# Causal attention output split into two half-sums over four 32-partition PSUM strips, with two merged stores and a deferred add

A Trainium2 kernel in raw Bass, reviewed for correctness before it was run.

## The reference

~~~python
import numpy as np
import jax
import jax.numpy as jnp
def _softmax(x, axis=-1):
    return jax.nn.softmax(x, axis=axis)
def _gelu(x):
    return jax.nn.gelu(x, approximate=True)
def _silu(x):
    return jax.nn.silu(x)
def _sigmoid(x):
    return jax.nn.sigmoid(x)
def _layernorm(x, axis=-1, eps=1e-05):
    m = jnp.mean(x, axis=axis, keepdims=True)
    v = jnp.var(x, axis=axis, keepdims=True)
    return (x - m) / jnp.sqrt(v + eps)
def _scatter_add(tgt, idx, src, axis=0):
    return tgt.at[idx].add(src)
def _segment_sum(src, seg, n):
    return jax.ops.segment_sum(src, seg, n)
kernel_name = 'mk_prb_d1_jaxref_r4_5be171'
def setup_inputs(seed: int=0):
    np.random.seed(seed)
    _w = jnp.asarray
    def _L0_attn_setup():
        import jax, jax.numpy as jnp
        import numpy as np
        D_MODEL = 256
        NUM_HEADS = 16
        D_K = D_MODEL // NUM_HEADS
        BATCH, SEQ = (2, 512)
        key = jax.random.key(seed)
        k = jax.random.split(key, 5)
        std = np.sqrt(2.0 / (D_MODEL + D_MODEL)).astype(np.float32)
        return {'x': jax.random.normal(k[0], (BATCH, SEQ, D_MODEL), dtype=jnp.float32), 'WQ': jax.random.normal(k[1], (D_MODEL, D_MODEL), dtype=jnp.float32) * std, 'WK': jax.random.normal(k[2], (D_MODEL, D_MODEL), dtype=jnp.float32) * std, 'WV': jax.random.normal(k[3], (D_MODEL, D_MODEL), dtype=jnp.float32) * std, 'WO': jax.random.normal(k[4], (D_MODEL, D_MODEL), dtype=jnp.float32) * std}
    _L0_attn_in = _L0_attn_setup()
    def _L0_ffn_setup():
        import jax, jax.numpy as jnp
        import numpy as np
        D, H, P, E, K, F = (256, 16, 64, 8, 2, 1024)
        B, S = (2, 512)
        NROT = 32
        BASE = 10000.0
        EPS = 1e-05
        def _ln(x, g, b):
            m = jnp.mean(x, -1, keepdims=True)
            v = jnp.mean(jnp.square(x - m), -1, keepdims=True)
            return (x - m) * jax.lax.rsqrt(v + EPS) * g + b
        def _rope(x):
            xr, xp = (x[..., :NROT], x[..., NROT:])
            half = NROT // 2
            inv = BASE ** (-jnp.arange(half, dtype=jnp.float32) / half)
            ang = jnp.arange(x.shape[2], dtype=jnp.float32)[:, None] * inv[None, :]
            cos, sin = (jnp.cos(ang), jnp.sin(ang))
            x1, x2 = (xr[..., :half], xr[..., half:])
            xr = jnp.concatenate([x1 * cos - x2 * sin, x1 * sin + x2 * cos], -1)
            return jnp.concatenate([xr, xp], -1)
        def _gate(x, Wsel):
            s = jax.nn.sigmoid(jnp.einsum('bsd,hed->bhse', x, Wsel))
            _, idx = jax.lax.top_k(s, K)
            mask = jax.nn.one_hot(idx, E, dtype=s.dtype).sum(-2)
            return s * mask
        def _moe_attn(x, Wq, Wk, Wv, Wo, Wsel_v, Wsel_o):
            q = _rope(jnp.einsum('bsd,hdp->bhsp', x, Wq))
            k = _rope(jnp.einsum('bsd,hdp->bhsp', x, Wk))
            gv = _gate(x, Wsel_v)
            v = jnp.einsum('bsd,bhse,hedp->bhsp', x, gv, Wv)
            att = jax.nn.softmax(jnp.einsum('bhsp,bhtp->bhst', q, k) / np.sqrt(P), axis=-1)
            o = jnp.einsum('bhst,bhtp->bhsp', att, v)
            go = _gate(x, Wsel_o)
            return jnp.einsum('bhsp,bhse,hepd->bsd', o, go, Wo)
        key = jax.random.key(seed)
        ks = jax.random.split(key, 10)
        f = lambda k, sh: jax.random.normal(k, sh, jnp.float32) * 0.02
        return dict(src=jax.random.normal(ks[0], (B, S, D), jnp.float32), Wq=f(ks[1], (H, D, P)), Wk=f(ks[2], (H, D, P)), Wv=f(ks[3], (H, E, D, P)), Wo=f(ks[4], (H, E, P, D)), Wsel_v=f(ks[5], (H, E, D)), Wsel_o=f(ks[6], (H, E, D)), ln1_g=jnp.ones(D, jnp.float32), ln1_b=jnp.zeros(D, jnp.float32), ln2_g=jnp.ones(D, jnp.float32), ln2_b=jnp.zeros(D, jnp.float32), W1=f(ks[7], (D, F)), b1=jnp.zeros(F, jnp.float32), W2=f(ks[8], (F, D)), b2=jnp.zeros(D, jnp.float32))
    _L0_ffn_in = _L0_ffn_setup()
    _d = {'L0_attn_x': _L0_attn_in['x'], 'L0_attn_WQ': _L0_attn_in['WQ'], 'L0_attn_WK': _L0_attn_in['WK'], 'L0_attn_WV': _L0_attn_in['WV'], 'L0_attn_WO': _L0_attn_in['WO'], 'L0_ffn_Wq': _L0_ffn_in['Wq'], 'L0_ffn_Wk': _L0_ffn_in['Wk'], 'L0_ffn_Wv': _L0_ffn_in['Wv'], 'L0_ffn_Wo': _L0_ffn_in['Wo'], 'L0_ffn_Wsel_v': _L0_ffn_in['Wsel_v'], 'L0_ffn_Wsel_o': _L0_ffn_in['Wsel_o'], 'L0_ffn_ln1_g': _L0_ffn_in['ln1_g'], 'L0_ffn_ln1_b': _L0_ffn_in['ln1_b'], 'L0_ffn_ln2_g': _L0_ffn_in['ln2_g'], 'L0_ffn_ln2_b': _L0_ffn_in['ln2_b'], 'L0_ffn_W1': _L0_ffn_in['W1'], 'L0_ffn_b1': _L0_ffn_in['b1'], 'L0_ffn_W2': _L0_ffn_in['W2'], 'L0_ffn_b2': _L0_ffn_in['b2']}
    _x0 = _d['L0_attn_x']
    _d['L0_attn_x'] = jax.random.normal(jax.random.fold_in(jax.random.key(seed), 1), (8, 512, 256), dtype=_x0.dtype)
    del _x0
    return _d
def reference(L0_attn_x, L0_attn_WQ, L0_attn_WK, L0_attn_WV, L0_attn_WO, L0_ffn_Wq, L0_ffn_Wk, L0_ffn_Wv, L0_ffn_Wo, L0_ffn_Wsel_v, L0_ffn_Wsel_o, L0_ffn_ln1_g, L0_ffn_ln1_b, L0_ffn_ln2_g, L0_ffn_ln2_b, L0_ffn_W1, L0_ffn_b1, L0_ffn_W2, L0_ffn_b2):
    def _L0_attn_ref(x, WQ, WK, WV, WO):
        import jax, jax.numpy as jnp
        import numpy as np
        D_MODEL = 256
        NUM_HEADS = 16
        D_K = D_MODEL // NUM_HEADS
        BATCH, SEQ = (2, 512)
        B, S, E = x.shape
        mask = jnp.where(jnp.triu(jnp.ones((S, S), dtype=bool), k=1), -jnp.inf, 0.0).astype(x.dtype)
        def heads(W):
            return (x @ W).reshape(B, S, NUM_HEADS, D_K).transpose(0, 2, 1, 3)
        Q, K, V = (heads(WQ), heads(WK), heads(WV))
        score = jnp.einsum('bhqd,bhkd->bhqk', Q, K) / jnp.sqrt(jnp.asarray(D_K, x.dtype))
        score = score + mask
        score = score - jnp.max(score, axis=-1, keepdims=True)
        score = jnp.exp(score)
        score = score / jnp.sum(score, axis=-1, keepdims=True)
        out = jnp.einsum('bhqk,bhkd->bhqd', score, V)
        out = out.transpose(0, 2, 1, 3).reshape(B, S, E)
        return out @ WO
    def _L0_ffn_ref(src, Wq, Wk, Wv, Wo, Wsel_v, Wsel_o, ln1_g, ln1_b, ln2_g, ln2_b, W1, b1, W2, b2):
        import jax, jax.numpy as jnp
        import numpy as np
        D, H, P, E, K, F = (256, 16, 64, 8, 2, 1024)
        B, S = (2, 512)
        NROT = 32
        BASE = 10000.0
        EPS = 1e-05
        def _ln(x, g, b):
            m = jnp.mean(x, -1, keepdims=True)
            v = jnp.mean(jnp.square(x - m), -1, keepdims=True)
            return (x - m) * jax.lax.rsqrt(v + EPS) * g + b
        def _rope(x):
            xr, xp = (x[..., :NROT], x[..., NROT:])
            half = NROT // 2
            inv = BASE ** (-jnp.arange(half, dtype=jnp.float32) / half)
            ang = jnp.arange(x.shape[2], dtype=jnp.float32)[:, None] * inv[None, :]
            cos, sin = (jnp.cos(ang), jnp.sin(ang))
            x1, x2 = (xr[..., :half], xr[..., half:])
            xr = jnp.concatenate([x1 * cos - x2 * sin, x1 * sin + x2 * cos], -1)
            return jnp.concatenate([xr, xp], -1)
        def _gate(x, Wsel):
            s = jax.nn.sigmoid(jnp.einsum('bsd,hed->bhse', x, Wsel))
            _, idx = jax.lax.top_k(s, K)
            mask = jax.nn.one_hot(idx, E, dtype=s.dtype).sum(-2)
            return s * mask
        def _moe_attn(x, Wq, Wk, Wv, Wo, Wsel_v, Wsel_o):
            q = _rope(jnp.einsum('bsd,hdp->bhsp', x, Wq))
            k = _rope(jnp.einsum('bsd,hdp->bhsp', x, Wk))
            gv = _gate(x, Wsel_v)
            v = jnp.einsum('bsd,bhse,hedp->bhsp', x, gv, Wv)
            att = jax.nn.softmax(jnp.einsum('bhsp,bhtp->bhst', q, k) / np.sqrt(P), axis=-1)
            o = jnp.einsum('bhst,bhtp->bhsp', att, v)
            go = _gate(x, Wsel_o)
            return jnp.einsum('bhsp,bhse,hepd->bsd', o, go, Wo)
        src2 = _moe_attn(src, Wq, Wk, Wv, Wo, Wsel_v, Wsel_o)
        src = src + src2
        src = _ln(src, ln1_g, ln1_b)
        src2 = jax.nn.relu(src @ W1 + b1) @ W2 + b2
        src = src + src2
        return _ln(src, ln2_g, ln2_b)
    x = L0_attn_x
    xn = _layernorm(x, axis=-1)
    x = x + _L0_attn_ref(xn, L0_attn_WQ, L0_attn_WK, L0_attn_WV, L0_attn_WO) + _L0_ffn_ref(xn, L0_ffn_Wq, L0_ffn_Wk, L0_ffn_Wv, L0_ffn_Wo, L0_ffn_Wsel_v, L0_ffn_Wsel_o, L0_ffn_ln1_g, L0_ffn_ln1_b, L0_ffn_ln2_g, L0_ffn_ln2_b, L0_ffn_W1, L0_ffn_b1, L0_ffn_W2, L0_ffn_b2)
    return x
_drawn_inputs = setup_inputs
def setup_inputs(seed=0):
    import zlib
    import numpy as np
    out = dict(_drawn_inputs(seed))
    spreads = {'L0_ffn_ln1_g': (1.0, 0.2),
     'L0_ffn_ln1_b': (0.0, 0.1),
     'L0_ffn_ln2_g': (1.0, 0.2),
     'L0_ffn_ln2_b': (0.0, 0.1),
     'L0_ffn_b1': (0.0, 0.4),
     'L0_ffn_b2': (0.0, 0.1)}
    factors = {'L0_ffn_Wq': 8.0,
     'L0_ffn_Wk': 8.0,
     'L0_ffn_Wv': 8.0,
     'L0_ffn_Wo': 8.0,
     'L0_ffn_Wsel_v': 8.0,
     'L0_ffn_Wsel_o': 8.0}
    for name, (base, spread) in spreads.items():
        noise = np.random.default_rng([zlib.crc32(name.encode()), seed]).standard_normal(out[name].shape)
        drawn = base * np.exp(spread * noise) if base else spread * noise
        out[name] = jnp.asarray(drawn.astype(out[name].dtype))
    for name, factor in factors.items():
        out[name] = (out[name] * factor).astype(out[name].dtype)
    return out
~~~

## The kernel before

This version passed the check below.

Parts that the change does not touch are left out, as marked.

~~~python
from contextlib import ExitStack
import concourse.bass as bass
from concourse import mybir
B, S, D = 8, 512, 256
H = 16
CA = D // H
P, E = 64, 8
F = 1024
NROT = 32
HALF = NROT // 2
EPS = 1e-5
NP = 128
TT = S // NP
KC = D // NP
FC = F // NP
HP = H // 2
NQK = 4 * P
NA = 6 * CA
NPROJ = NQK + NA
STK = 6 * CA
STRIP = 2 * CA
BIG = 1e30
SIG_ONE = 17.4
PAIRS = B * HP
SLOTS = 8
UNITS = 2 * SLOTS
PRO, FIRST, INNER, LAST, TAIL = range(5)
BEHIND = ("R", "AT", "AC", "ON", "U", "UH", "UL", "J", "YA")
AHEAD = ("P", "V", "QK", "ST", "QH", "QL", "SO", "RP", "RS", "PA", "PB", "VN", "SQ", "SK")
PE_FILL = [[("R", 0), ("AT", 0), ("AC", 0)],
# ... lines 31 to 37 left out
ACT_FILL = [[("AT", 0), ("AC", 0)],
# ... lines 39 to 45 left out
DVE_FILL = [[("ON", 0), ("U", 0)],
# ... lines 47 to 53 left out
POOL_FILL = [[],
# ... lines 55 to 61 left out
V_ORDER = [(0, 0), (0, 1), (1, 0), (1, 1), (0, 2), (0, 3), (1, 2), (1, 3)]
# ... lines 63 to 72 left out
W_JOBS = {k: [j for j in fills(k, PE_FILL) if j[0] in ("AT", "AC", "P", "V", "QK")] for k in range(5)}
NW = len(W_JOBS[INNER])
W_BASE = {PRO: 0, FIRST: len(W_JOBS[PRO]), INNER: len(W_JOBS[PRO]) + len(W_JOBS[FIRST]) - NW}
# ... lines 76 to 89 left out
T_JOBS = {(k, i): t_jobs(k, i) for k in range(5) for i in range(2)}
NT = [len(T_JOBS[INNER, i]) for i in range(2)]
T_BASE = {}
for i in range(2):
    T_BASE[PRO, i] = 0
    T_BASE[FIRST, i] = len(T_JOBS[PRO, i])
    T_BASE[INNER, i] = T_BASE[LAST, i] = T_BASE[FIRST, i] + len(T_JOBS[FIRST, i]) - NT[i]
    T_BASE[TAIL, i] = T_BASE[LAST, i] + len(T_JOBS[LAST, i])
def t_at(kind, it, bank, job):
    return it * NT[bank] + T_BASE[kind, bank] + T_JOBS[kind, bank].index(job)
def build(nc, x, wqk, wv, wo, wsel, w_out, w1, w2, b1, rows, ident, ident_h, mask, rope, rank, out):
    f32, bf16, f32r = mybir.dt.float32, mybir.dt.bfloat16, mybir.dt.float32r
    ALU, ACT, AX = mybir.AluOpType, mybir.ActivationFunctionType, mybir.AxisListType
    x_v = x.rearrange("b (t p) d -> b p t d", p=NP)
    out_v = out.rearrange("b (t p) d -> b p t d", p=NP)
    xs_d = nc.dram_tensor("xs_d", (B, 2, NP, S * KC), f32).ap()
    gv_d = nc.dram_tensor("gv_d", (HP, B, NP, TT * 2 * E), f32).ap()
    go_d = nc.dram_tensor("go_d", (B, HP, 2, E, S), f32).ap()
    a_d = nc.dram_tensor("a_d", (B, HP, 2, CA, S), f32).ap()
    den_d = nc.dram_tensor("den_d", (B, HP, 2, S), f32).ap()
    rden_d = nc.dram_tensor("rden_d", (B, H, S), f32).ap()
    with ExitStack() as ctx:
        def sb(name, shape, dt=f32):
            return ctx.enter_context(nc.sbuf_tensor(name, shape, dt))
        def sem(name):
            return ctx.enter_context(nc.semaphore(name))
        ident_sb = sb("ident_sb", [NP, NP])
        ident_hb = sb("ident_hb", [NP, NP], bf16)
        mask_sb = sb("mask_sb", [NP, NP], bf16)
        rope_sb = sb("rope_sb", [NP, 2, TT, HALF])
        rank_sb = sb("rank_sb", [NP, E])
        b1_sb = sb("b1_sb", [NP, FC])
        zero_hb = sb("zero_hb", [NP, S], bf16)
        primer = sb("primer", [1, 8])
        wq_st = sb("wq_st", [NP, KC * NPROJ])
# ... lines 125 to 145 left out
        v_next = sb("v_next", [NP, TT, 2, P])
        v_sb = sb("v_sb", [NP, TT, 2, P])
        va_next = sb("va_next", [NP, TT, 2, CA])
        va = sb("va", [NP, TT, 2, STRIP])
        nmax = sb("nmax", [NP, UNITS])
        den = sb("den", [NP, TT, 2])
        rden = sb("rden", [NP, TT, 2])
        rden_w = sb("rden_w", [NP, TT, 2, P])
        probs = sb("probs", [NP, 2, 2, S])
        pt_e = sb("pt_e", [NP, 2, TT, S])
        pt_c = sb("pt_c", [NP, 2, TT, S])
        oo = sb("oo", [NP, 2, S])
        uf = sb("uf", [NP, 2, S])
        u_h = sb("u_h", [NP, 2, S], f32r)
        u_l = sb("u_l", [NP, 2, S], f32r)
        a_out = sb("a_out", [2 * STRIP, S])
        stats = sb("stats", [NP, TT, 6])
        mv = sb("mv", [NP, TT, 2])
        var = sb("var", [NP, TT])
        root = sb("root", [NP, TT])
        rstd = sb("rstd", [NP, TT])
        best = sb("best", [NP, TT, 2 * H])
        rest = rot[:, 0].rearrange("q t g c -> q g t c")
        pe8 = pt_e[:].rearrange("q j t s -> q (j t) s")
        pc8 = pt_c[:].rearrange("q j t s -> q (j t) s")
        def rows_view(ap):
            return ap.rearrange("q a (c n) -> q (a c) n", n=D)
        x_sb = [rows_view(pc8[:, 2 * i:2 * i + 2]) for i in range(2)]
        xn = [rows_view(pc8[:, 4 + 2 * i:6 + 2 * i]) for i in range(2)]
        logit = [rows_view(go[:, 2 * i:2 * i + 2]) for i in range(2)]
        sig, level = rows_view(go[:, 4:6]), rows_view(go[:, 6:8])
        pick, two = rows_view(pe8[:, 0:2]), rows_view(pe8[:, 2:4])
        gv_out = pe8[:, 4].rearrange("q (p t n) -> q p t n", p=HP, t=TT)
        go_out = pe8[:, 5].rearrange("q (t n) -> q t n", t=TT)
        goT_out = pe8[:, 6]
        wsel_sb = vm[:, 0].rearrange("q (k n) -> q k n", k=KC)
        w1_sb = go[:, 0:4].rearrange("q (k a) s -> q k (a s)", k=KC)
        w2_sb = go[:, 4:8].rearrange("q a (c n) -> q (a c) n", n=D)
        hT = pe8
        x_c = x_sb
        s1 = [rows_view(probs[:, 0]), rows_view(pc8[:, 4:6])]
        s1T = probs[:, 1]
        acc = rows_view(pc8[:, 6:8])
        aT = uf
        rden_b = oo
        rows_sb = raw[:].rearrange("q t n -> q (t n)")[:, 0:5 * D].rearrange("q (r n) -> q r n", n=D)
        w_out_sb = vm[:, 0].rearrange("q (k n) -> q k n", k=KC)
        fin = st[:, 0].rearrange("q (t n) -> q t n", t=TT)
        den_all, rden_all = st[:, 1, 0:S], st[:, 1, S:2 * S]
        bank = [ctx.enter_context(nc.psum_tensor(f"bank{i}", [NP, S], f32)) for i in range(8)]
        ybank = bank[0:2]
        sbank = bank[2:4]
        tbank = bank[4:6]
        wbank = bank[6:8]
        consts_in = sem("consts_in")
        zeroed = sem("zeroed")
        xa_in = [sem("xa_in0"), sem("xa_in1")]
        wq_in = sem("wq_in")
        st_in = [sem("st_in0"), sem("st_in1")]
        wsplit_step = sem("wsplit_step")
        wq_split = sem("wq_split")
        wv_split = [sem("wv_split0"), sem("wv_split1")]
        wo_split = [sem("wo_split0"), sem("wo_split1")]
        norm_step = sem("norm_step")
# ... lines 210 to 268 left out
        def _(sp):
# ... lines 270 to 272 left out
            def load_wq(p):
                sp.dma_start(wq_st[:], wqk[bass.ds(p, 1)].rearrange("o q c -> (o q) c")).then_inc(wq_in, 16)
            def load_wv(p, j):
                sp.dma_start(st[:, j], wv[bass.ds(p, 1), :, j].rearrange("o q c -> (o q) c")).then_inc(st_in[j], 16)
            def load_wo(p, j):
                sp.dma_start(st[:, j], wo[bass.ds(p, 1), :, j].rearrange("o q c -> (o q) c")).then_inc(st_in[j], 16)
            def load_x_rows(b):
                sp.dma_start(x_sb[b % 2], x_v[b]).then_inc(xa_in[b % 2], 16)
# ... lines 281 to 303 left out
            store_gates(B - 1)
            sp.wait_ge(xs_out, 16 * B)
            sp.wait_ge(gv_stored, 16 * B)
            sp.wait_ge(go_stored, 16 * B)
            def load_x(b, half):
                sp.dma_start(xx.bitcast(f32)[:, half].rearrange("q l k c -> q (l k c)"), xs_d[bass.ds(b, 1), half].rearrange("o q c -> (o q) c")).then_inc(x_in[half], 16)
            def load_gv(p, b):
                sp.dma_start(gv[:].rearrange("q t j e -> q (t j e)"), gv_d[bass.ds(p, 1), bass.ds(b, 1)].rearrange("o r q c -> (o r q) c")).then_inc(gv_in, 16)
            def load_go(p, b, half):
                es = slice(half * E // 2, (half + 1) * E // 2)
                for j in range(2):
                    sp.dma_start(go[j * P:(j + 1) * P, es, :], go_d[bass.ds(b, 1), bass.ds(p, 1), j, es, :].rearrange("o r e s -> (o r) e s").to_broadcast([P, E // 2, S])).then_inc(go_in[half], 16)
            def store_a(p, b, kind, it):
                at, prior, _ = w_at(kind, it, ("AC", 0))
                sp.wait_ge(w_free[at], prior + 1)
                for j in range(2):
                    sp.dma_start(a_d[bass.ds(b, 1), bass.ds(p, 1), j].rearrange("o r c s -> (o r c) s"), a_out[j * STRIP:j * STRIP + CA, :]).then_inc(a_stored, 16)
                    sp.dma_start(den_d[bass.ds(b, 1), bass.ds(p, 1), j].rearrange("o r s -> (o r) s"), a_out[j * STRIP + CA:j * STRIP + CA + 1, :]).then_inc(a_stored, 16)
            def v_full(kind, it, i):
                sp.wait_ge(w_full, w_at(kind, it, ("V", i))[2] + 1)
            def v_gated(kind, it):
                at, prior, _ = w_at(kind, it, ("V", 7))
                sp.wait_ge(w_free[at], prior + 1)
            def body(p, b, kind, before=None, after=None, weights=False, more=False):
                it = p * B + b
                if weights:
                    sp.wait_ge(wq_split, p + 1)
                    load_wq(p + 1)
                    for j in range(2):
                        sp.wait_ge(wo_split[j], p + 1)
                        load_wv(p + 1, j)
                if before is not None:
                    store_a(*before, kind, it)
# ... lines 337 to 371 left out
                body(p, 0, INNER, before=(p - 1, B - 1), after=(p, 2))
                middle(p)
                ends(p)
            body(HP - 1, 0, INNER, before=(HP - 2, B - 1), after=(HP - 1, 2))
            middle(HP - 1)
            body(HP - 1, B - 2, INNER, before=(HP - 1, B - 3))
            body(HP - 1, B - 1, LAST, before=(HP - 1, B - 2))
            sp.wait_ge(stack_ready, PAIRS)
            sp.wait_ge(qk_high, 2 * PAIRS)
            sp.dma_start(rows_sb, rows).then_inc(c_in, 16)
            sp.wait_ge(v_ready, 8 * PAIRS)
            sp.dma_start(w_out_sb, w_out).then_inc(c_in, 16)
            store_a(HP - 1, B - 1, TAIL, PAIRS - 1)
            for b in range(2):
                sp.dma_start(x_c[b], x_v[b]).then_inc(xc_in[b], 16)
            sp.wait_ge(a_stored, 64 * PAIRS + 16)
            sp.wait_ge(wo_split[1], HP)
            sp.dma_start(den_all, den_d.rearrange("b p j s -> (b p j) s")).then_inc(den_in, 16)
            sp.wait_ge(u_ready, E * PAIRS)
            sp.dma_start(w1_sb, w1).then_inc(c_in, 16)
            sp.dma_start(w2_sb, w2).then_inc(c_in, 16)
            def load_aT(b):
                for k in range(KC):
                    sp.dma_start(aT[:, k], a_d[b, k * HP // 2:(k + 1) * HP // 2].rearrange("p j c s -> (p j c) s")).then_inc(aT_in, 16)
                    sp.dma_start(rden_b[:, k], rden_d[b, k * HP:(k + 1) * HP].unsqueeze(1).to_broadcast([HP, CA, S])).then_inc(aT_in, 16)
            sp.wait_ge(rden_made, 1)
            sp.dma_start(rden_d.rearrange("b h s -> (b h) s"), rden_all).then_inc(rden_out, 16)
            sp.wait_ge(rden_out, 16)
            sp.wait_ge(o_done, E * PAIRS)
            load_aT(0)
            for b in range(B):
                if b + 1 < B:
                    sp.wait_ge(c_full["w1"], wo_at(b) + 1)
                    load_aT(b + 1)
                sp.wait_ge(fin_ready, b + 1)
                sp.dma_start(out_v[b], fin).then_inc(out_stored, 16)
                if b + 2 < B:
                    load = sp.dma_start(x_c[b % 2], x_v[b + 2])
                    load.then_inc(xc_in[b % 2], 16)
            sp.wait_ge(out_stored, B * 16)
        @block.gpsimd
        def _(pool):
            nc.gpsimd.memset(zero_hb[:], 0.0).then_inc(zeroed, 1)
            nc.gpsimd.memset(va[:], 0.0).then_inc(zeroed, 1)
            pool.wait_ge(zeroed, 2)
            nc.gpsimd.memset(va[:, :, :, CA:CA + 1], 1.0).then_inc(zeroed, 1)
            pool.wait_ge(zeroed, 3)
            def halves(high, low, src, zeros, step, done):
                nc.gpsimd.tensor_tensor(high, src, zeros, ALU.add).then_inc(wsplit_step, 1)
                pool.wait_ge(wsplit_step, step)
                nc.gpsimd.tensor_tensor(low, src, high.bitcast(f32), ALU.subtract).then_inc(done, 1)
            def split_wq(p):
                pool.wait_ge(wq_in, 16 * p + 16)
                halves(wq_h[:], wq_l[:], wq_st[:].rearrange("q (k n) -> q k n", k=KC),
                       zero_hb[:, None, 0:NPROJ].to_broadcast([NP, KC, NPROJ]), 5 * p + 1, wq_split)
            def split_wv(p, j):
                pool.wait_ge(st_in[j], 32 * p + 16)
                halves(wv_h[:, j], wv_l[:, j], st[:, j].rearrange("q (k n) -> q k n", k=KC),
                       zero_hb[:, None, :].to_broadcast([NP, KC, S]), 5 * p + 2 + j, wv_split[j])
            def split_wo(p, j):
                pool.wait_ge(st_in[j], 32 * p + 32)
                es = slice(j * E // 2, (j + 1) * E // 2)
                halves(wo_h[:, es].rearrange("q (a e) d -> q a (e d)", a=2), wo_l[:, es].rearrange("q (a e) d -> q a (e d)", a=2),
                       st[:, j].rearrange("q (a n) -> q a n", a=2),
                       zero_hb[:, None, :].to_broadcast([NP, 2, S]), 5 * p + 4 + j, wo_split[j])
            def split_x(b):
                pool.wait_ge(xh_ready, b + 1)
                nc.gpsimd.tensor_tensor(xx[:, :, 1].rearrange("q h k c -> q k h c"), y_sb[:, b].rearrange("q k (h c) -> q k h c", h=2),
                                        xx.bitcast(f32)[:, :, 0].rearrange("q h k c -> q k h c"), ALU.subtract).then_inc(xl_ready, 1)
# ... lines 441 to 446 left out
            def body(kind, it, p=None, wv_next=False, wo_now=False):
                n = it + 1 if kind != PRO else 0
                def step(k):
                    pool.wait_ge(pool_step, n * 5 + k)
                def proj_done():
                    for t in (TT - 2, TT - 1):
                        at, prior, _ = w_at(kind, it, ("P", t))
                        pool.wait_ge(w_free[at], prior + 1)
                src = raw[:, :, NQK:NQK + 4 * CA].rearrange("q t (g c) -> q g t c", g=4)
                zeros = zero_hb[:, 0:4 * TT * CA].rearrange("q (g t c) -> q g t c", g=4, t=TT)
# ... lines 457 to 462 left out
                def do(job):
# ... lines 464 to 500 left out
                    elif name == "PB":
                        step(3)
                        nc.gpsimd.tensor_tensor(part[:, :, :, 1, :], rest, zeros, ALU.add).then_inc(pool_step, 1)
                        step(4)
                        nc.gpsimd.tensor_tensor(part[:, :, :, 2, :], rest, part[:, :, :, 1, :], ALU.subtract).then_inc(pool_step, 1)
# ... lines 506 to 517 left out
                for s in range(SLOTS):
# ... lines 519 to 522 left out
                    if wo_now and s == SLOTS - 2:
                        pool.wait_ge(o_done, (it - 1) * E + E // 2)
                        split_wo(p, 0)
                if wo_now:
                    pool.wait_ge(o_done, it * E)
                    split_wo(p, 1)
                if wv_next:
                    for j in range(2):
                        pool.wait_ge(w_full, w_at(kind, it, ("V", 5 + 2 * j))[2] + 1)
                        split_wv(p + 1, j)
            body(PRO, 0)
# ... lines 534 to 544 left out
            body(INNER, PAIRS - B, HP - 1, wo_now=True)
            with pool.Fori(1, B - 1) as b:
                body(INNER, b + (PAIRS - B))
            body(LAST, PAIRS - 1)
            body(TAIL, PAIRS - 1)
            pool.wait_ge(c_in, 64)
            for b in range(B):
                pool.wait_ge(acc_ready, b + 1)
                nc.gpsimd.tensor_tensor(acc, acc, rows_sb[:, 2:3, :].to_broadcast([NP, TT, D]), ALU.mult).then_inc(fin_step, 1)
                pool.wait_ge(fin_step, 2 * b + 1)
                nc.gpsimd.tensor_tensor(acc, acc, rows_sb[:, 3:4, :].to_broadcast([NP, TT, D]), ALU.add).then_inc(fin_step, 1)
                pool.wait_ge(fin_step, 2 * b + 2)
                pool.wait_ge(resid_ready, b + 1)
                if b > 0:
                    pool.wait_ge(out_stored, 16 * b)
                nc.gpsimd.tensor_tensor(fin, acc, x_c[b % 2], ALU.add).then_inc(fin_ready, 1)
        @block.tensor
        def _(pe):
            pe.wait_ge(consts_in, 7 * 16)
            pe.wait_ge(zeroed, 3)
            def turn_in(b):
                pe.wait_ge(xn_ready, b + 1)
                for k in range(KC):
                    if b > 0:
                        pe.wait_ge(a_free[k], b)
                    for t in range(TT):
                        mm = nc.tensor.transpose(bank[k][:, t * NP:(t + 1) * NP], xn[b % 2][:, t, k * NP:(k + 1) * NP], ident_sb[:])
                    mm.then_inc(a_full[k], 1)
            def gate_logits(b):
                for k in range(KC):
                    pe.wait_ge(a_free[k], b + 1)
                for i in range(2):
                    if b > 0:
                        pe.wait_ge(a_free[2 + i], b)
                    for t in (2 * i, 2 * i + 1):
                        for k in range(KC):
                            mm = nc.tensor.matmul(bank[2 + i][:, (t % 2) * D:(t % 2 + 1) * D], y_sb[:, b, k, t * NP:(t + 1) * NP], wsel_sb[:, k, :], start=k == 0, stop=k == KC - 1)
                    mm.then_inc(a_full[2 + i], 1)
            def turn_gates(b):
                pe.wait_ge(gates_ready, b + 1)
                if b > 0:
                    pe.wait_ge(a_free[4], b)
                for t in range(TT):
                    mm = nc.tensor.transpose(bank[4][:, t * NP:(t + 1) * NP], go_out[:, t, :], ident_sb[:])
                mm.then_inc(a_full[4], 1)
            for b in range(B):
                turn_in(b)
# ... lines 592 to 595 left out
            for free in a_free:
                pe.wait_ge(free, B)
            def three(out, chunks):
                n = 0
# ... lines 600 to 604 left out
            def scores(s, n, first=False):
# ... lines 606 to 609 left out
                if s % 2 == 0:
                    for i, (q, k) in enumerate(((q_h, k_h), (q_h, k_l), (q_l, k_h))):
                        for j in range(2):
                            rows_j = slice(j * P, (j + 1) * P)
                            mm = nc.tensor.matmul(sbank[j][:], q[rows_j, qs], k[rows_j, :], start=i == 0, stop=i == 2)
                            if i == 2:
                                mm.then_inc(s_full, 1)
                    return
                for j in range(2):
                    nc.tensor.matmul(sbank[j][:, 0:(qt + 1) * NP], stackT[:, j, qs], stackT[:, 2 + j, 0:(qt + 1) * NP], start=True, stop=False)
                    nc.tensor.matmul(sbank[j][:, qs], ident_hb[:], mask_sb[:], start=False, stop=True).then_inc(s_full, 1)
            def body(kind, it):
                n = it + 1 if kind != PRO else 0
# ... lines 623 to 632 left out
                def turn(s):
                    for j in range(2):
                        o = t_bank(j, ("turn", s))
                        pe.wait_ge(exp_done, it * UNITS + 2 * s + j + 1)
                        for c in range(TT if s % 2 == 0 else s // 2 + 1):
                            mm = nc.tensor.transpose(o[:, c * NP:(c + 1) * NP], probs[:, s % 2, j, c * NP:(c + 1) * NP], ident_sb[:])
                        mm.then_inc(t_full[j], 1)
                def project(t):
                    o = w_bank(("P", t))
# ... lines 642 to 654 left out
                def turn_heads(i):
                    o = w_bank(("QK", i))
                    pe.wait_ge(rope_ready, n + 1)
                    for t in range(TT):
                        mm = nc.tensor.transpose(o[:, t * NP:(t + 1) * NP], raw[:, t, i * NP:(i + 1) * NP], ident_sb[:])
                    mm.then_inc(w_full, 1)
                def turn_stack(i):
                    o = t_bank(i, ("ST", i))
                    pe.wait_ge(stack_ready, n + 1)
                    for g in range(2):
                        for t in range(TT):
                            mm = nc.tensor.transpose(o.bitcast(bf16)[0:STK, (g * TT + t) * NP:(g * TT + t + 1) * NP],
                                                     stack[:, 2 * i + g, t].rearrange("q s c -> q (s c)"), ident_hb[:])
                    mm.then_inc(t_full[i], 1)
                def turn_rden():
                    o = t_bank(0, ("R", 0))
                    pe.wait_ge(rden_wide, of + 1)
                    for t in range(TT):
                        mm = nc.tensor.transpose(o[:, t * NP:(t + 1) * NP], rden_w[:, t].rearrange("q j c -> q (j c)"), ident_sb[:])
                    mm.then_inc(t_full[0], 1)
                def turned_before(s):
                    for i in range(2):
                        if kind == TAIL:
                            pe.wait_ge(t_free[i], t_at(LAST, it, i, ("turn", s)) + 1)
                        else:
                            pe.wait_ge(t_free[i], t_at(INNER, it, i, ("turn", s)) + 1 - NT[i])
                def attend():
                    o = w_bank(("AT", 0))
                    pe.wait_ge(vc_ready, 2 * of + 1)
                    turned_before(6)
                    for k in range(TT):
                        for j in range(2):
                            mm = nc.tensor.matmul(o[j * P:(j + 1) * P, :], v_sb[:, k, j, :], pt_e[:, j, k, :], start=k == 0, stop=k == TT - 1)
                    mm.then_inc(w_full, 1)
                def attend_causal():
                    o = w_bank(("AC", 0))
                    pe.wait_ge(vc_ready, 2 * of + 2)
                    turned_before(7)
                    for k in range(TT):
                        for j in range(2):
                            mm = nc.tensor.matmul(o[j * STRIP:(j + 1) * STRIP, k * NP:S], va[:, k, j, :], pt_c[:, j, k, k * NP:S], start=k == 0, stop=k == TT - 1,
                                                  skip_group_check=True)
                    mm.then_inc(w_full, 1)
                def mix(e):
                    pe.wait_ge(uh_done, of * E + e + 1)
                    pe.wait_ge(ul_done, of * E + e + 1)
                    if e == 0:
                        pe.wait_ge(y_free, of + 1)
                    if e % 4 == 0:
                        pe.wait_ge(wo_split[e // 4], (of >> 3) + 1)
                    for i in range(KC):
                        c = slice(i * NP, (i + 1) * NP)
                        for k, (w, u) in enumerate(((wo_h, u_h), (wo_h, u_l), (wo_l, u_h))):
                            mm = nc.tensor.matmul(ybank[i][:], w[:, e, c], u[:, e % 2], start=e == 0 and k == 0, stop=e == E - 1 and k == 2,
                                                  skip_group_check=True)
                    mm.then_inc(o_done, 1)
                def do(job):
                    name, i = job
# ... lines 713 to 820 left out
        def _(act):
# ... lines 822 to 836 left out
            def logits_out(b):
                for i in range(2):
                    act.wait_ge(a_full[2 + i], b + 1)
                    nc.scalar.activation(logit[b % 2][:, 2 * i:2 * i + 2, :], bank[2 + i][:].rearrange("q (t n) -> q t n", t=2), ACT.Copy).then_inc(a_free[2 + i], 1)
                act.wait_ge(a_free[3], b + 1)
                if b > 0:
                    act.wait_ge(gates_ready, b)
                nc.scalar.activation(sig, logit[b % 2], ACT.Sigmoid).then_inc(sig_ready, 1)
            def gates_out(b):
                act.wait_ge(a_full[4], b + 1)
                if b > 0:
                    act.wait_ge(go_stored, 16 * b)
                nc.scalar.activation(goT_out, bank[4][:], ACT.Copy).then_inc(a_free[4], 1)
            roots(0)
            for b in range(B):
# ... lines 852 to 858 left out
            def exps(s, n):
                qt, w = s // 2, S if s % 2 == 0 else (s // 2 + 1) * NP
                for j in range(2):
                    act.wait_ge(nmax_ready, n * UNITS + 2 * s + j + 1)
                    kw = {"accum_out": den[:, qt, j:j + 1]} if s % 2 == 0 else {}
                    nc.scalar.activation(probs[:, s % 2, j, 0:w], sbank[j][:, 0:w], ACT.Exp, bias=nmax[:, 2 * s + j:2 * s + j + 1], **kw).then_inc(exp_done, 1)
            def body(kind, it):
                n = it + 1 if kind != PRO else 0
                of = it if kind == TAIL else it - 1
                def turned(s):
# ... lines 869 to 871 left out
                    for j in range(2):
                        act.wait_ge(t_full[j], t_at(kind, it, j, ("turn", s)) + 1)
                        nc.scalar.activation(dst[:, j, 0:m, qt * NP:(qt + 1) * NP], tbank[j][:, 0:m * NP].rearrange("q (c m) -> q c m", m=NP),
                                             ACT.Copy).then_inc(t_free[j], 1)
                def w_filled(job):
                    at, prior, total = w_at(kind, it, job)
                    act.wait_ge(w_full, total + 1)
                    return wbank[at], w_free[at]
                def do(job):
                    name, i = job
                    if name == "P":
                        o, free = w_filled(job)
                        if i == 0 and kind != PRO:
                            act.wait_ge(stack_ready, n)
                        nc.scalar.activation(raw[:, i, :], o[:, 0:NPROJ], ACT.Copy).then_inc(free, 1)
                    elif name == "QH":
                        o, _ = w_filled(("QK", i))
                        nc.scalar.activation((q_h, k_h)[i][:], o[:], ACT.Copy, scale=(P ** -0.5, 1.0)[i]).then_inc(qk_high, 1)
                    elif name == "SO":
                        act.wait_ge(t_full[i], t_at(kind, it, i, ("ST", i)) + 1)
                        nc.scalar.activation(stackT[:, 2 * i:2 * i + 2, :], tbank[i].bitcast(bf16)[0:STK, :].rearrange("q (g s) -> q g s", g=2),
                                             ACT.Copy, scale=(CA ** -0.5, 1.0)[i]).then_inc(t_free[i], 1)
                    elif name == "AT":
                        o, free = w_filled(job)
                        nc.scalar.activation(oo[:, 0], o[:], ACT.Copy).then_inc(free, 1)
                    elif name == "AC":
                        o, free = w_filled(job)
                        act.wait_ge(a_stored, 64 * of + 16)
                        nc.scalar.activation(a_out[:], o[0:2 * STRIP, :], ACT.Copy).then_inc(free, 1)
                    else:
                        act.wait_ge(u_ready, of * E + i + 1)
                        act.wait_ge(o_done, of * E + i - 1) if kind == TAIL or i > 1 else None
                        nc.scalar.activation(u_h[:, i % 2], uf[:, i % 2], ACT.Copy).then_inc(uh_done, 1)
                if kind in (PRO, TAIL):
                    for job in fills(kind, ACT_FILL):
                        do(job)
                    if kind == PRO:
                        exps(0, 0)
                    return
                for s in range(SLOTS):
                    if s < SLOTS - 1:
                        exps(s + 1, it)
                    elif kind != LAST:
                        exps(0, n)
# ... lines 916 to 924 left out
            def s1_out(b):
                for k in range(KC):
                    act.wait_ge(c_full[f"w{k}"], s1T_at(b) + 1)
                    nc.scalar.activation(s1T[:, k, :], cbank[f"w{k}"][:], ACT.Copy).then_inc(c_free[f"w{k}"], 1)
            roots(B)
            s1_out(0)
            for b in range(B):
                for f in range(FC):
                    if f == FC // 2 and b + 1 < B:
                        roots(B + 2 * b + 1)
                    if f == 0 and b > 0:
                        act.wait_ge(c_full["z1"], b)
                    act.wait_ge(c_full[f"f{f % 2}"], b * (FC // 2) + f // 2 + 1)
                    nc.scalar.activation(hT[:, f, :], cbank[f"f{f % 2}"][:], ACT.Relu, bias=b1_sb[:, f:f + 1]).then_inc(c_free[f"f{f % 2}"], 1)
                if b + 1 < B:
# ... lines 940 to 942 left out
        def _(dve):
# ... lines 944 to 946 left out
            nb = 0
            def made(ins):
                nonlocal nb
                nb += 1
                ins.then_inc(norm_step, 1)
                dve.wait_ge(norm_step, nb)
            def normalize(dst, src, n):
# ... lines 954 to 958 left out
                made(last)
                nc.vector.tensor_scalar(var[:], mv[:, :, 1], EPS, None, ALU.add).then_inc(var_ready, 1)
                dve.wait_ge(root_ready, n + 1)
                made(nc.vector.reciprocal(rstd[:], root[:]))
# ... lines 963 to 1011 left out
            def body(kind, it):
# ... lines 1013 to 1030 left out
                def do(job):
# ... lines 1032 to 1042 left out
                    elif name == "RECIP":
                        dve.wait_ge(exp_done, it * UNITS + 14)
                        if kind != FIRST:
                            dve.wait_ge(rden_wide, it)
                        nc.vector.reciprocal(rden[:].rearrange("q t j -> q (t j)"), den[:].rearrange("q t j -> q (t j)")).then_inc(rden_ready, 1)
                    elif name == "ON":
                        _, free, count = w_filled(("AT", 0))
                        dve.wait_ge(free, count)
                        r = t_at(kind, it, 0, ("R", 0)) + 1
                        dve.wait_ge(t_full[0], r)
                        nc.vector.tensor_tensor(oo[:, 1], oo[:, 0], tbank[0][:], ALU.mult).then_inc(t_free[0], 1)
                        dve.wait_ge(t_free[0], r)
                    elif name == "U":
                        if i % 4 == 0:
                            dve.wait_ge(go_in[i // 4], 32 * of + 32)
                        if i > 1 or kind == TAIL:
                            dve.wait_ge(ul_done, of * E + i - 1)
                        nc.vector.tensor_tensor(uf[:, i % 2], oo[:, 1], go[:, i], ALU.mult).then_inc(u_ready, 1)
                    else:
                        dve.wait_ge(o_done, of * E + E)
                        b = (it + 7) & 7 if kind == INNER else of % B
                        for k in range(KC):
# ... lines 1065 to 1088 left out
            def first_norm(b, n):
                for i in range(2):
                    dve.wait_ge(c_full[f"y{i}"], b + 1)
                if b > 1:
                    dve.wait_ge(acc_ready, b - 1)
                last = normalize(s1[b % 2], lambda t: cbank[f"y{t // 2}"][:, (t % 2) * D:(t % 2 + 1) * D], n)
                made(last)
                for i in range(2):
                    nc.vector.memset(primer[:, 3 + i:4 + i], 0.0).then_inc(c_free[f"y{i}"], 1)
                made(nc.vector.tensor_tensor(s1[b % 2], s1[b % 2], row(0), ALU.mult))
                nc.vector.tensor_tensor(s1[b % 2], s1[b % 2], row(1), ALU.add).then_inc(s1_ready, 1)
            def with_bias(b):
                dve.wait_ge(s1_ready, b + 1)
                for k in range(KC):
                    dve.wait_ge(c_full[f"w{k}"], s1T_at(b) + 1)
                made(nc.vector.tensor_tensor(s1[b % 2], s1[b % 2], row(4), ALU.add))
            dve.wait_ge(c_in, 32)
            dve.wait_ge(den_in, 16)
            nc.vector.reciprocal(rden_all, den_all).then_inc(rden_made, 1)
            first_norm(0, B)
            for b in range(B):
                if b + 1 < B:
                    first_norm(b + 1, B + 2 * b + 1)
                with_bias(b)
                dve.wait_ge(aT_in, 64 * b + 64)
                nc.vector.tensor_tensor(aT[:], aT[:], rden_b[:], ALU.mult).then_inc(aT_ready, 1)
                if b > 0:
                    dve.wait_ge(fin_ready, b)
                for i in range(2):
                    dve.wait_ge(c_full[f"z{i}"], b + 1)
                    made(nc.vector.tensor_tensor(acc[:, 2 * i:2 * i + 2, :], cbank[f"z{i}"][:].rearrange("q (t d) -> q t d", t=2), s1[b % 2][:, 2 * i:2 * i + 2, :], ALU.add))
                    nc.vector.memset(primer[:, 5:6], 0.0).then_inc(c_free[f"z{i}"], 1)
                normalize(acc, lambda t: acc[:, t, :], B + 2 * b + (2 if b + 1 < B else 1)).then_inc(acc_ready, 1)
                dve.wait_ge(xc_in[b % 2], 16 * (b // 2) + 16)
                for i in range(2):
                    dve.wait_ge(c_full[f"w{i}"], wo_at(b) + 1)
                    last = nc.vector.tensor_tensor(x_c[b % 2][:, 2 * i:2 * i + 2, :], cbank[f"w{i}"][:].rearrange("q (t d) -> q t d", t=2), x_c[b % 2][:, 2 * i:2 * i + 2, :], ALU.add)
                    last.then_inc(c_free[f"w{i}"], 1)
                dve.wait_ge(c_free["w1"], wo_at(b) + 1)
                nc.vector.memset(primer[:, 6:7], 0.0).then_inc(resid_ready, 1)
def kernel(**inputs):
# ... lines 1130 to 1163 left out
    args = [nc.dram_tensor("in_" + k, v.shape, mb.dt.from_np(v.dtype), kind="ExternalInput").ap() for k, v in arrays.items()]
    out = nc.dram_tensor("out", (B, S, D), mb.dt.float32, kind="ExternalOutput").ap()
# ... lines 1166 to 1169 left out
~~~

## The change

The causal attention-times-V step runs its key tiles as two partial sums per head: tiles 0 and 3 on PSUM partitions 0-63, and tiles 1 and 2 on partitions 64-127. The two heads and two halves therefore occupy all four column groups of the PE array. The whole bank is copied to `a_out` and stored by two wide DMAs that carry numerators and denominators together, replacing four narrower ones. The halves are added in the last phase, after they return from DRAM, over columns 128 onward, which are the only columns the second half contributes to.

~~~diff
--- before.py
+++ after.py
@@ -104,10 +104,9 @@
     out_v = out.rearrange("b (t p) d -> b p t d", p=NP)
     xs_d = nc.dram_tensor("xs_d", (B, 2, NP, S * KC), f32).ap()
     gv_d = nc.dram_tensor("gv_d", (HP, B, NP, TT * 2 * E), f32).ap()
     go_d = nc.dram_tensor("go_d", (B, HP, 2, E, S), f32).ap()
-    a_d = nc.dram_tensor("a_d", (B, HP, 2, CA, S), f32).ap()
-    den_d = nc.dram_tensor("den_d", (B, HP, 2, S), f32).ap()
+    a_d = nc.dram_tensor("a_d", (B, 2, HP, 2, STRIP, S), f32).ap()
     rden_d = nc.dram_tensor("rden_d", (B, H, S), f32).ap()
     with ExitStack() as ctx:
         def sb(name, shape, dt=f32):
             return ctx.enter_context(nc.sbuf_tensor(name, shape, dt))
@@ -157,9 +156,9 @@
         oo = sb("oo", [NP, 2, S])
         uf = sb("uf", [NP, 2, S])
         u_h = sb("u_h", [NP, 2, S], f32r)
         u_l = sb("u_l", [NP, 2, S], f32r)
-        a_out = sb("a_out", [2 * STRIP, S])
+        a_out = sb("a_out", [4 * STRIP, S])
         stats = sb("stats", [NP, TT, 6])
         mv = sb("mv", [NP, TT, 2])
         var = sb("var", [NP, TT])
         root = sb("root", [NP, TT])
@@ -186,13 +185,14 @@
         s1 = [rows_view(probs[:, 0]), rows_view(pc8[:, 4:6])]
         s1T = probs[:, 1]
         acc = rows_view(pc8[:, 6:8])
         aT = uf
+        aT_late = rot[:].rearrange("q a t g c -> q (a t g c)").rearrange("q (k s) -> q k s", k=KC)
         rden_b = oo
         rows_sb = raw[:].rearrange("q t n -> q (t n)")[:, 0:5 * D].rearrange("q (r n) -> q r n", n=D)
         w_out_sb = vm[:, 0].rearrange("q (k n) -> q k n", k=KC)
         fin = st[:, 0].rearrange("q (t n) -> q t n", t=TT)
-        den_all, rden_all = st[:, 1, 0:S], st[:, 1, S:2 * S]
+        den_all, rden_all = st[:, 1].rearrange("q (g s) -> q g s", g=2), st[:, 0, 0:S]
         bank = [ctx.enter_context(nc.psum_tensor(f"bank{i}", [NP, S], f32)) for i in range(8)]
         ybank = bank[0:2]
         sbank = bank[2:4]
         tbank = bank[4:6]
@@ -315,11 +315,10 @@
                     sp.dma_start(go[j * P:(j + 1) * P, es, :], go_d[bass.ds(b, 1), bass.ds(p, 1), j, es, :].rearrange("o r e s -> (o r) e s").to_broadcast([P, E // 2, S])).then_inc(go_in[half], 16)
             def store_a(p, b, kind, it):
                 at, prior, _ = w_at(kind, it, ("AC", 0))
                 sp.wait_ge(w_free[at], prior + 1)
-                for j in range(2):
-                    sp.dma_start(a_d[bass.ds(b, 1), bass.ds(p, 1), j].rearrange("o r c s -> (o r c) s"), a_out[j * STRIP:j * STRIP + CA, :]).then_inc(a_stored, 16)
-                    sp.dma_start(den_d[bass.ds(b, 1), bass.ds(p, 1), j].rearrange("o r s -> (o r) s"), a_out[j * STRIP + CA:j * STRIP + CA + 1, :]).then_inc(a_stored, 16)
+                for g in range(2):
+                    sp.dma_start(a_d[bass.ds(b, 1), g, bass.ds(p, 1)].rearrange("o r j c s -> (o r j c) s"), a_out[2 * g * STRIP:2 * (g + 1) * STRIP, :]).then_inc(a_stored, 16)
             def v_full(kind, it, i):
                 sp.wait_ge(w_full, w_at(kind, it, ("V", i))[2] + 1)
             def v_gated(kind, it):
                 at, prior, _ = w_at(kind, it, ("V", 7))
@@ -383,21 +382,25 @@
             sp.dma_start(w_out_sb, w_out).then_inc(c_in, 16)
             store_a(HP - 1, B - 1, TAIL, PAIRS - 1)
             for b in range(2):
                 sp.dma_start(x_c[b], x_v[b]).then_inc(xc_in[b], 16)
-            sp.wait_ge(a_stored, 64 * PAIRS + 16)
-            sp.wait_ge(wo_split[1], HP)
-            sp.dma_start(den_all, den_d.rearrange("b p j s -> (b p j) s")).then_inc(den_in, 16)
+            sp.wait_ge(a_stored, 32 * PAIRS + 16)
+            for j in range(2):
+                sp.wait_ge(wo_split[j], HP)
+            for g in range(2):
+                sp.dma_start(den_all[:, g], a_d[:, g, :, :, CA, :].rearrange("b p j s -> b (p j) s")).then_inc(den_in, 16)
             sp.wait_ge(u_ready, E * PAIRS)
             sp.dma_start(w1_sb, w1).then_inc(c_in, 16)
             sp.dma_start(w2_sb, w2).then_inc(c_in, 16)
             def load_aT(b):
                 for k in range(KC):
-                    sp.dma_start(aT[:, k], a_d[b, k * HP // 2:(k + 1) * HP // 2].rearrange("p j c s -> (p j c) s")).then_inc(aT_in, 16)
+                    for g in range(2):
+                        sp.dma_start((aT, aT_late)[g][:, k], a_d[b, g, k * HP // 2:(k + 1) * HP // 2, :, 0:CA, :].rearrange("p j c s -> (p j) c s")).then_inc(aT_in, 16)
                     sp.dma_start(rden_b[:, k], rden_d[b, k * HP:(k + 1) * HP].unsqueeze(1).to_broadcast([HP, CA, S])).then_inc(aT_in, 16)
             sp.wait_ge(rden_made, 1)
             sp.dma_start(rden_d.rearrange("b h s -> (b h) s"), rden_all).then_inc(rden_out, 16)
             sp.wait_ge(rden_out, 16)
+            sp.wait_ge(ul_done, E * PAIRS)
             sp.wait_ge(o_done, E * PAIRS)
             load_aT(0)
             for b in range(B):
                 if b + 1 < B:
@@ -556,8 +559,10 @@
                 pool.wait_ge(fin_step, 2 * b + 2)
                 pool.wait_ge(resid_ready, b + 1)
                 if b > 0:
                     pool.wait_ge(out_stored, 16 * b)
+                else:
+                    pool.wait_ge(rden_out, 16)
                 nc.gpsimd.tensor_tensor(fin, acc, x_c[b % 2], ALU.add).then_inc(fin_ready, 1)
         @block.tensor
         def _(pe):
             pe.wait_ge(consts_in, 7 * 16)
@@ -689,12 +694,13 @@
                 def attend_causal():
                     o = w_bank(("AC", 0))
                     pe.wait_ge(vc_ready, 2 * of + 2)
                     turned_before(7)
-                    for k in range(TT):
-                        for j in range(2):
-                            mm = nc.tensor.matmul(o[j * STRIP:(j + 1) * STRIP, k * NP:S], va[:, k, j, :], pt_c[:, j, k, k * NP:S], start=k == 0, stop=k == TT - 1,
-                                                  skip_group_check=True)
+                    for ks in ((0, 1), (3, 2)):
+                        for g, k in enumerate(ks):
+                            for j in range(2):
+                                c = slice((2 * g + j) * STRIP, (2 * g + j + 1) * STRIP)
+                                mm = nc.tensor.matmul(o[c, k * NP:S], va[:, k, j, :], pt_c[:, j, k, k * NP:S], start=k < 2, stop=k > 1, skip_group_check=True)
                     mm.then_inc(w_full, 1)
                 def mix(e):
                     pe.wait_ge(uh_done, of * E + e + 1)
                     pe.wait_ge(ul_done, of * E + e + 1)
@@ -895,10 +901,10 @@
                         o, free = w_filled(job)
                         nc.scalar.activation(oo[:, 0], o[:], ACT.Copy).then_inc(free, 1)
                     elif name == "AC":
                         o, free = w_filled(job)
-                        act.wait_ge(a_stored, 64 * of + 16)
-                        nc.scalar.activation(a_out[:], o[0:2 * STRIP, :], ACT.Copy).then_inc(free, 1)
+                        act.wait_ge(a_stored, 32 * of + 16)
+                        nc.scalar.activation(a_out[:], o[:], ACT.Copy).then_inc(free, 1)
                     else:
                         act.wait_ge(u_ready, of * E + i + 1)
                         act.wait_ge(o_done, of * E + i - 1) if kind == TAIL or i > 1 else None
                         nc.scalar.activation(u_h[:, i % 2], uf[:, i % 2], ACT.Copy).then_inc(uh_done, 1)
@@ -1102,16 +1108,18 @@
                 for k in range(KC):
                     dve.wait_ge(c_full[f"w{k}"], s1T_at(b) + 1)
                 made(nc.vector.tensor_tensor(s1[b % 2], s1[b % 2], row(4), ALU.add))
             dve.wait_ge(c_in, 32)
-            dve.wait_ge(den_in, 16)
-            nc.vector.reciprocal(rden_all, den_all).then_inc(rden_made, 1)
+            dve.wait_ge(den_in, 32)
+            made(nc.vector.tensor_tensor(den_all[:, 0, NP:S], den_all[:, 0, NP:S], den_all[:, 1, NP:S], ALU.add))
+            nc.vector.reciprocal(rden_all, den_all[:, 0]).then_inc(rden_made, 1)
             first_norm(0, B)
             for b in range(B):
                 if b + 1 < B:
                     first_norm(b + 1, B + 2 * b + 1)
                 with_bias(b)
-                dve.wait_ge(aT_in, 64 * b + 64)
+                dve.wait_ge(aT_in, 96 * b + 96)
+                made(nc.vector.tensor_tensor(aT[:, :, NP:S], aT[:, :, NP:S], aT_late[:, :, NP:S], ALU.add))
                 nc.vector.tensor_tensor(aT[:], aT[:], rden_b[:], ALU.mult).then_inc(aT_ready, 1)
                 if b > 0:
                     dve.wait_ge(fin_ready, b)
                 for i in range(2):
~~~

## The check

The check is the build for the chip, then a run in the instruction-level simulator with its race detector on. The run must end, and the outputs must be finite and agree with the reference within bounds. The ways it can end:

A. it passes
B. a data race: two accesses to the same memory (SBUF, PSUM or DRAM) that nothing orders, a PSUM bank conflict among them
C. a semaphore race: a wait that different increments can meet, or an increment or clear that is not ordered with a wait and can change what the wait sees
D. deadlock or hang: instructions wait on each other for ever, whether the build finds the cycle, the simulator stops, or the run times out
E. NaN or inf turns up in an output or on the way
F. wrong values: finite, but they differ from the reference by more than the check allows
G. a read of memory that was never written or still holds another tile's data, or an access out of bounds
H. the build refuses the kernel: no space, an operand or instruction that the hardware rules do not allow, or a check of the builder such as low-precision accumulation
I. the chip stops the program with an error

## The review, before the run

**PSUM strips (`attend_causal`).** The loop gives g=0 the tiles k=0 and k=3, and g=1 the tiles k=1 and k=2.
- The output slice starts at partition 0, 32, 64 or 96, so each (g, j) has its own quadrant. The Trainium skill's PSUM page says `first_mm` clears bits per bank and quadrant, so the four interleaved groups do not disturb each other.
- g=0 starts at k=0 over columns 0:512 and adds 384:512. g=1 starts at k=1 over 128:512 and adds 256:512. `start=k < 2, stop=k > 1` matches this order.
- Every key tile is used exactly once.

**Columns never written by g=1.** Partitions 64:128, columns 0:128 are not written by this job, yet `nc.scalar.activation(a_out[:], o[:], ...)` reads them.
- The w banks already hold finite fp32 there from earlier P, V or QK jobs on all 128 partitions, so nothing is uninitialised.
- A start clears bits, not data. `gate_logits` already relies on this: its second start in a bank clears the first half's bits before the bank is read.
- The stale block reaches `a_d`, but both later adds take only `NP:S`, so it never enters a result.
- The read follows `w_full`, and the next writer waits on `w_free`.

**Store layout.** Partition (2g+j)·32+c of `a_out` goes to `a_d[b, g, p, j, c]`, and the slice `2*g*STRIP:2*(g+1)*STRIP` is 64 rows in (j, c) order. `a_out` grows only in partitions, so it takes no more bytes per partition.

**`a_stored` counts.** There are now two DMAs per pair, or 32. The existing offset of 16 stays, giving `32 * of + 16` in ACT and `32 * PAIRS + 16` = 2064 in SP. ACT waits for every store issued so far before overwriting, so no partial count can satisfy the wait.

**Denominators.** Two loads fill `st[:, 1]`, and DVE waits `den_in` 32.
- Source (b, p·2+j) maps to partition b·16+h, which is what `rden_d` expects. The [8,16,512] source into a [128,512] destination has a precedent in the `rden_b` load.
- `rden_all` now sits in `st[:, 0]`. SP waits both `wo_split[j]` at HP before the loads, so the DVE write follows Pool's last read of `st[:, 0]`.
- `fin` shares those bytes. Pool now waits `rden_out` 16 at b=0, so the reciprocal has been stored first.
- `made(...)` orders the add before the reciprocal.

**`aT` and `aT_late`.** Six DMAs per batch give 96, and the wait is `96 * b + 96`.
- Reload waits for `c_full["w1"]`, which follows `aT_ready`, which follows the DVE add and multiply. No buffer is overwritten in flight.
- `aT_late` occupies `rot`. `stack_ready` at PAIRS and `qk_high` at 2·PAIRS are waited earlier on SP and follow the part-splitting and rope consumers of `rot`. `ul_done` adds another ordered edge.
- `rot` must hold 1024 floats. Its plane 0 is 4·4·16 = 256, so four planes are needed. Four rope products fit, but the allocation is in lines left out.
- The add is wrapped in `made`, so the multiply sees finished data.

**Numerics.** All values stay fp32 and only the summation order changes. Tile 0 alone feeds query columns 0:128, and it lies in g=0. Denominator row `CA` is split and added in the same way.

**Least trust.** The matmul output starting at partition 96 is new; the visible matmuls before the change start at 0, 32 or 64. The skill's TensorE page lists 96 as a legal column tile and measures a 4×4 packing. A builder rule on inferred tile positions would still refuse it. The size of `rot` is the second such place.

Chances: A 0.70, B 0.06, C 0.02, D 0.02, E 0.02, F 0.04, G 0.03, H 0.10, I 0.01.

Forecast: A

## The result

The version passed the check. It also gave the right result on a Trainium2 chip.

## Which parts matter

Each of these was run through the same check:

- the change without its part at lines 395 to 400 (from `sp.dma_start(aT[:, k], a_d[b, k * HP // 2:(k + 1) * HP // 2].rearrange`) of the kernel before: was refused by the build ("IndexError: slice (Some(0), Some(4), None) for dimension 1 is out of range [0, 2] for [8, 2, 8, 2, 32, 512] /   line 1172, in kernel: build(nc, *args, out) /   line 268, in build: @block.sync")
- the change without its part at lines 899 to 1113 (from `act.wait_ge(a_stored, 64 * of + 16)`) of the kernel before: was refused by the build ("AssertionError: activation partition size mismatch: AP[0] has 128 partitions, AP[1] has 64 partitions /   line 826, in build: @block.scalar /   line 928, in _: body(INNER, it)")

## Why

The version passed and gave the right result on the chip. Both runs with a part left out stopped at the build. They show that the new layout and its users must change together, but they do not test any ordering.

**Four accumulation groups in one bank.** `c = slice((2 * g + j) * STRIP, (2 * g + j + 1) * STRIP)` gives starts 0, 32, 64 and 96, one quadrant per (g, j). By the Trainium skill's PSUM page, a start clears bits over the bank and the written quadrants only, so interleaved groups stay independent. Each group has one start (tile 0 or 1) and one later addition (tile 3 or 2). The later tile's columns, 384:512 or 256:512, lie inside what the start wrote. Had `start=k == 0` stayed, the strips at 64 and 96 would have had no start and could have added onto an earlier job's data (not run).

**The unwritten block.** Partitions 64:128, columns 0:128 of the bank get no output from this job, yet ACT copies them and SP stores them. No result uses them: the denominators are added over `den_all[:, 1, NP:S]` and the numerators over `aT_late[:, :, NP:S]`. Queries 0:128 need only key tile 0, which lies in the first half. An add over 0:S would have brought stale values into those queries (not run).

**Store counts.** Each pair now issues two stores, so `a_stored` rises by 32.
- ACT waits `32 * of + 16`, and the last SP wait is 32·64 + 16 = 2064.
- Had only the old `64 * of + 16` been kept, ACT at `of` = 1 would have waited for 80 while pair 0 brings the count to 48. In code order SP's next store comes after its wait on the `w_free` that ACT's copy raises. Each would then have waited for the other (not run). The run without the whole part at lines 899 to 1113 does not reach this, because the 128-partition output against the 64-partition input is refused first.

**Layout.** The source rows of `a_out` are ordered (g, j, c), and `a_d` is indexed [b, g, p, j, c, s]. The first run without a part confirms the shape [8, 2, 8, 2, 32, 512]: the old load slices 0:4 in a dimension of size 2. The loads take `CA` as the denominator row and `0:CA` as the numerators, in (p, j) order, the head order that `rden_d` uses.

**Reuse of `st`.** `den_all` now fills `st[:, 1]`, so `rden_all` moves to `st[:, 0]`. SP waits on both `wo_split[j]` before the loads, and DVE waits `den_in` 32, so Pool's last split of that half comes before the reciprocal's write. `fin` uses the same bytes, and `pool.wait_ge(rden_out, 16)` holds its first write until the reciprocals are stored. The visible chain through `aT_in` and `resid_ready` appears to order this as well. Whether the explicit wait is needed was not run.

**`aT` and `aT_late`.** There are six loads per batch, hence `96 * b + 96`. `made(...)` completes the add before the multiply. Keeping 64 would have let DVE start before all six had landed (not run).

**Not settled.** The allocation of `rot` and the code that writes it before the last phase are in lines left out; the reads through `rest` in `PB` are printed. The pass shows that the view fits and that the detector found no race, but the exact ordering edge is not visible. Nor is it shown whether the added `ul_done` wait is needed: `mix` already waits on `ul_done` before it raises `o_done`.

## On a chip

For this version the chip run gave the right result, which agrees with the simulator's treatment of four column strips in one bank, partition 96 included. The quadrant rule for start bits rests on the skill's PSUM page, which also warns that bits and data persist in a bank from earlier work. Whether the new layout saves time on the chip is not shown.

## The review in hindsight

The forecast was right. The deciding steps were the quadrant count for the four groups and the finding that both later adds "take only `NP:S`", which makes the stale block harmless. The count of 2064 fits two stores per pair, and the `st[:, 0]` chain through `wo_split` and `rden_out` covers the reuse of `st`; the reuse of `rot` rests on lines left out.

The two places marked as least trusted, partition 96 and the size of `rot`, were both accepted by the build. The second could not be closed from the printed lines.

One weak step is "`ul_done` adds another ordered edge". It does not say which access that edge orders. The visible code shows that `mix` waits on `ul_done` before `o_done`, so the wait looks redundant there. The review also did not say that `resid_ready`, through the `aT_in` chain, appears to order `fin` after the `rden_d` store without the added wait. Neither point changes the forecast.

## What to carry to other kernels

When an accumulation is split into several groups open at once in one PSUM bank, check that each group has its own 32-partition quadrant and its own start, or that groups sharing a quadrant use disjoint columns and only the first matmul issued there has a start, or (trn2 only) that VectorE memsets the region to 0 first and no matmul there has a start; the skill's PSUM page gives the clearing rule. If some columns are written by one group only, check that every later add leaves the other group's stale columns out. When a change alters the number of DMAs or the shape of a buffer, redo every count and slice that uses it: here both runs with one part left out were refused by the build, each over a shape. A stale semaphore count by itself was not run, and these refusals do not show that the build would catch one.
